# A change to a kernel

A Trainium2 kernel in raw Bass. Each change is traced through the code before it is run; then its result is given, and at the end why.

## The inputs

From the reference program:

~~~python
kernel_name = 'mk_gps_d2_gnn_r16_5f9f5f'
~~~

The reference program's inputs, by name, type and shape:

~~~text
x: float32 [6250, 256]
src: int32 [100000]
dst: int32 [100000]
L0_gnn_W: float32 [256, 256]
L0_mix_W_qkv: float32 [256, 384]
L0_mix_W_out: float32 [128, 256]
L0_mix_b_out: float32 [256]
L0_ffn_gate_w: float32 [256, 16]
L0_ffn_gate_b: float32 [16]
L0_ffn_w1: float32 [16, 256, 512]
L0_ffn_b1: float32 [16, 512]
L0_ffn_w2: float32 [16, 512, 256]
L0_ffn_b2: float32 [16, 256]
L0_ffn_gamma: float32 [256]
L0_ffn_beta: float32 [256]
L1_gnn_W: float32 [256, 512]
L1_gnn_b: float32 [256]
L1_mix_Wq: float32 [256, 256]
L1_mix_bq: float32 [256]
L1_mix_Wk: float32 [256, 256]
L1_mix_bk: float32 [256]
L1_mix_Wv: float32 [256, 256]
L1_mix_bv: float32 [256]
L1_mix_Wo: float32 [256, 256]
L1_mix_bo: float32 [256]
L1_mix_W1: float32 [256, 1024]
L1_mix_b1: float32 [1024]
L1_mix_W2: float32 [1024, 256]
L1_mix_b2: float32 [256]
L1_mix_ln1_g: float32 [256]
L1_mix_ln1_b: float32 [256]
L1_mix_ln2_g: float32 [256]
L1_mix_ln2_b: float32 [256]
L1_ffn_attention_mask: float32 [8, 1, 1, 256]
L1_ffn_wr: float32 [256, 1]
L1_ffn_br: float32 [1]
L1_ffn_w1: float32 [256, 1024]
L1_ffn_b1: float32 [1024]
L1_ffn_w2: float32 [1024, 256]
L1_ffn_b2: float32 [256]
~~~

## The kernel

This version passes the check below. Parts that the changes do not touch are left out, as marked.

~~~python
from contextlib import ExitStack
import concourse.bass as bass
from concourse import mybir
ALU = mybir.AluOpType
ACT = mybir.ActivationFunctionType
AX_X = mybir.AxisListType.X
F32 = mybir.dt.float32
F32R = mybir.dt.float32r
BF16 = mybir.dt.bfloat16
I32 = mybir.dt.int32
U32 = mybir.dt.uint32
RMAX = bass.bass_isa.ReduceOp.max
ds = bass.ds
P = 128
# ... lines 15 to 17 left out
T = -(-N_NODES // P)
# ... lines 19 to 21 left out
GE = 4
ET = 784
G = ET // GE
EDGES = ET * P
NO_EDGE = EDGES
KVW = 257
# ... lines 28 to 33 left out
HEAD = 32
# ... lines 35 to 43 left out
def after(eng, sem, n):
    if isinstance(n, int) and n <= 0:
        return
    eng.wait_ge(sem, n)
# ... lines 48 to 102 left out
class Scope:
    def __init__(self, nc, ctx, tag):
        self.nc, self.ctx, self.tag = nc, ctx, tag
    def sb(self, name, shape, dt=F32):
        return self.ctx.enter_context(self.nc.sbuf_tensor(f"{self.tag}_{name}", shape, dt))
    def bank(self, name, *shape):
        whole = self.ctx.enter_context(self.nc.psum_tensor(f"{self.tag}_{name}", [P, 512], F32))
        if not shape:
            return whole[:, :]
        if len(shape) == 1:
            return whole[:, 0:shape[0]]
        return whole[:, 0:shape[0] * shape[1]].rearrange("p (a b) -> p a b", b=shape[1])
    def banks(self, name, n, *shape):
        return [self.bank(f"{name}{i}", *shape) for i in range(n)]
    def sem(self, name):
        return self.nc.alloc_semaphore(f"{self.tag}_{name}")
# ... lines 119 to 165 left out
class Kernel:
# ... lines 167 to 187 left out
            self.before = s.sb("before", [P, P])
# ... lines 189 to 228 left out
                    self.att_Wo = s.sb("Wo", [P, KB, D])
                    self.att_b1 = s.sb("b1", [P, FB1])
                    self.att_vecs = {n: s.sb(n, [P, D]) for n in ("bo", "ln2_b", "gnn_b", "ln1_g", "ln1_b")}
                    self.run([self.combine_stage, self.attend_stage])
            self.run([self.select_stage])
    def run(self, stages):
        for f in stages:
            if self.left > 0:
                f()
                self.left -= 1
    def layer0_front(self):
        nc = self.nc
        with ExitStack() as ctx:
            s = self.scope(ctx, "l0")
            self.M = s.sb("M", [P, KB, D])
            self.W0 = s.sb("W0", [P, KB, 2 * D])
            self.dinv = s.sb("dinv", [P, T])
            self.srcI = s.sb("srcI", [P, ET], I32)
            self.dstF = s.sb("dstF", [P, ET])
            self.dst_lo = s.sb("dst_lo", [P, ET], BF16)
# ... lines 249 to 255 stand in the diff
        nc, io = self.nc, self.io
        X, XT = self.X, self.XT
        HE = 16
        AHEAD = 13
        NX = T - AHEAD
        NH = 4
        NS = 4
        PAIRS = T // 2
        NE = 14
        S = NX - 2 * NE
        LATE = NE - NH
        early = list(range(LATE, NE)) + list(range(LATE))
        XC = 7
        GP = G // 2
        LOW = P // 2
        HIGH = ROWS // LOW
        assert ET == HE * T and NX % 2 == 0 and T % 2 == 1
        with ExitStack() as ctx:
            s = self.scope(ctx, "front")
            dst_i = s.sb("dst_i", [P, ET], I32)
# ... lines 276 to 281 left out
            dst_rows = s.sb("dst_rows", [GP, 2 * GE * P], I32)
# ... lines 283 to 303 left out
            deg_bank = s.bank("deg")
# ... lines 305 to 307 left out
            h_ps = s.banks("h_ps", NH, 2, D)
            names = """consts_in edges_in rows_in src_in x_in w_in zero_ready zeroed cols reach_ready reach_out reach_in hot_ready hot_used
                deg_chain spread_ready halves_ready deg_done inv_ready stats_ready var_ready sd_ready rstd_ready shift_ready xn_ready turned_ready xt_kept h_done raw_kept raw_ready hs_ready"""
            (consts_in, edges_in, rows_in, src_in, x_in, w_in, zero_ready, zeroed, cols, reach_ready, reach_out, reach_in, hot_ready, hot_used,
# ... lines 312 to 315 left out
            with nc.Block() as block:
                @block.sync
                def _(sp):
                    sp.dma_start(dst_i[:, :], io["dst_cols"]).then_inc(edges_in, 16)
                    sp.dma_start(self.iota[:, :], io["iota"]).then_inc(edges_in, 16)
# ... lines 321 to 385 left out
                def _(act):
                    def apply(t, p):
                        after(act, shift_ready, t + 1)
                        after(act, turned_ready, t - 1)
                        nc.scalar.activation(xn[p][:, :], X[:, ds(t * D, D)], ACT.Identity, bias=shift[p][:, 0:1], scale=rs[p][:, 0:1]).then_inc(xn_ready, 1)
# ... lines 391 to 393 left out
                    def keep(j):
                        act.wait_ge(h_done, j + 1)
                        nc.scalar.copy(raw[j][:, :, :], h_ps[j % NH][:, :, :]).then_inc(raw_kept, 1)
                    def scale(i, n=2):
# ... lines 398 to 400 left out
                        for k in range(n):
                            nc.scalar.activation(hs[c][:, k, :], h_ps[i % NH][:, k, :], ACT.Copy, scale=self.dinv[:, 2 * i + k:2 * i + k + 1]).then_inc(hs_ready, 1)
# ... lines 403 to 416 left out
                    for i in range(AHEAD // 2):
# ... lines 418 to 423 left out
                        scale(NE + i)
# ... lines 425 to 427 left out
                    scale(NE + AHEAD // 2)
                    copy_xt(T - 1, 0)
                    for i in range(NE + AHEAD // 2 + 1, PAIRS):
                        scale(i)
                    scale(PAIRS, 1)
                @block.vector
                def _(dve):
# ... lines 435 to 441 left out
                    nc.vector.tensor_copy(iota_2[:, :, :], self.iota[:, :].unsqueeze(2).broadcast_to([P, P, 2]))
# ... lines 443 to 445 left out
                    def in_pairs(cols, t, n):
                        return cols[:, ds(HE * t, HE)].rearrange("p (c k) -> p c k", k=2).unsqueeze(2).broadcast_to([P, HE // 2, n, 2])
                    def low(t, p):
                        after(dve, hot_used, t - 1)
                        nc.vector.tensor_tensor(lo_hot[p][:, :, :, :], in_pairs(dst_lo, t, LOW), iota_2[:, 0:LOW, :].unsqueeze(1).broadcast_to([P, HE // 2, LOW, 2]), ALU.is_equal).then_inc(hot_ready, 1)
                    def high(t, p):
                        nc.vector.tensor_tensor(hi_hot[p][:, :, :, :], in_pairs(dst_hi, t, HIGH), iota_2[:, 0:HIGH, :].unsqueeze(1).broadcast_to([P, HE // 2, HIGH, 2]), ALU.is_equal).then_inc(hot_ready, 1)
# ... lines 453 to 473 left out
                    def scale(m):
# ... lines 475 to 479 left out
                        for k in range(2):
                            last = nc.vector.tensor_scalar(raw[i][:, k, :], (raw[i] if i < LATE else h_ps[i % NH])[:, k, :],
# ... lines 482 to 493 left out
                    nc.vector.tensor_tensor(self.dinv[:, :], inv[:, :], has[:, :], ALU.mult).then_inc(deg_chain, 1)
                    dve.wait_ge(deg_chain, 4)
                    scale(0)
                    scale(1)
                    for i in range(1, AHEAD // 2):
                        for k in range(2):
                            norms(2 * i + k, k, i)
                        scale(2 * i)
                        scale(2 * i + 1)
                    norms(AHEAD - 1, 0, AHEAD // 2)
                    for m in range(AHEAD // 2 * 2, NE):
                        scale(m)
                    dve.wait_ge(rows_in, 16)
                    by_group = dst_rows[:, :].rearrange("p (c e) -> p c e", c=2)
                    for k, op in enumerate((ALU.min, ALU.max)):
                        nc.vector.tensor_reduce(reach[:, k, :], by_group, AX_X, op).then_inc(reach_ready, 1)
                    dve.wait_ge(src_in, 16)
                    link(nc.vector.tensor_scalar(part[:, :], self.srcI[:, :], 127, None, ALU.bitwise_and))
                    link(nc.vector.tensor_copy(self.src_lo[:, :], part[:, :]))
                    link(nc.vector.tensor_scalar(part[:, :], self.srcI[:, :], 7, None, ALU.logical_shift_right))
                    link(nc.vector.tensor_copy(self.src_hi[:, :], part[:, :]))
# ... lines 515 to 521 stand in the diff
                        after(pe, hot_ready, 2 * t + 2)
                        for c in range(HE):
                            last = nc.tensor.matmul(by_half, lo_hot[p][:, c // 2, :, c % 2], hi_hot[p][:, c // 2, :, c % 2],
                                                    start=(isinstance(t, int) and t == 0 and c == 0),
                                                    stop=(isinstance(t, int) and t == T - 1 and c == HE - 1))
                        last.then_inc(hot_used, 1)
                    def turn(t, p):
                        after(pe, xn_ready, t + 1)
                        after(pe, xt_kept, t - 1)
                        for b in range(KB):
                            last = nc.tensor.transpose(turned[p][:, b, :], xn[p][:, b * P:(b + 1) * P], self.ident[:, :])
                        last.then_inc(turned_ready, 1)
                    def project(t):
                        i = t // 2
                        pe.wait_ge(xt_kept, t + 1)
                        if t % 2 == 0:
                            if NH <= i < NE:
                                pe.wait_ge(raw_kept, i - NH + 1)
                            elif NE <= i < NE + NH:
                                pe.wait_ge(raw_ready, early.index(i - NH) + 1)
                            elif i >= NE + NH:
                                pe.wait_ge(hs_ready, 2 * (i - NH - NE + 1))
                        for c in range(KB):
                            last = nc.tensor.matmul(h_ps[i % NH][:, t % 2, :], XT[:, c, t * P:(t + 1) * P], self.W0[:, c, 0:D],
# ... lines 546 to 562 left out
                        project(i - S)
                    for k in range(2):
                        turn(NX - 2 + k, k)
                    pe.wait_ge(halves_ready, 1)
                    pe.wait_ge(spread_ready, 2)
                    nc.tensor.matmul(deg[:, :], spread_low[:, LOW:3 * LOW], halves[:, 0, :], start=True, stop=False)
                    nc.tensor.matmul(deg[:, :], spread_low[:, 0:2 * LOW], halves[:, 1, :], start=False, stop=True).then_inc(deg_done, 1)
                    project(2 * NE)
                    project(2 * NE + 1)
                    for i in range(AHEAD // 2):
                        for k in range(2):
                            turn(NX + 2 * i + k, k)
                        for k in range(2):
                            project(2 * (NE + i + 1) + k)
                    turn(T - 1, 0)
                    for t in range(2 * (NE + AHEAD // 2 + 1), T):
                        project(t)
    def gather_stage(self):
        nc, io = self.nc, self.io
        X = self.X
# ... lines 583 to 589 stand in the diff
        PT = 2 * GE
        PAIRS = G // 2
        with ExitStack() as ctx:
            s = self.scope(ctx, "gcn")
            msg = [self.XN[:, i * GE * D:(i + 1) * GE * D].rearrange("p (c d) -> p c d", d=D) for i in range(NB)]
            hot = [s.sb(f"hot{i}", [P, GE, P]) for i in range(NH // 2)]
            lo_hot = [s.sb(f"lo_hot{i}", [P, P, PT], BF16) for i in range(NS // 2)]
            hi_eq = [s.sb(f"hi_eq{i}", [P, T, PT], BF16) for i in range(2)]
            hi_hot = [s.sb(f"hi_hot{i}", [P, T, PT], BF16) for i in range(NS // 2)]
            seen_sb = [s.sb(f"seen_sb{i}", [P, PT * T], I32) for i in range(2)]
            tile_no = [s.sb(f"tile_no{i}", [P, PT * T]) for i in range(2)]
            last_seen = s.sb("last_seen", [P, PT * T])
            last_tile = s.sb("last_tile", [P, PT * T])
            bits = lo_hot[0][:, :, :].rearrange("p n c -> p (n c)").bitcast(I32)[:, 0:PT * T]
            steps = s.sb("steps", [P, 2])
            rest = self.XN[:, NB * GE * D:]
            two_of = lambda i: rest[:, 2 * G * i:2 * G * (i + 1)].rearrange("p (k g) -> p k g", k=2)
            one_of = lambda i: rest[:, G * i:G * (i + 1)]
            scale, tile_f, mask, reach_f = [two_of(i) for i in range(4)]
            taken = 2 * G
            for i in range(NH // 2):
                hot.append(rest[:, taken:taken + GE * P].rearrange("p (c n) -> p c n", n=P))
                taken += GE * P
            for i in range(NS // 2):
                lo_hot.append(rest[:, taken:taken + P * PT // 2].bitcast(BF16).rearrange("p (n c) -> p n c", c=PT))
                taken += P * PT // 2
                hi_hot.append(rest[:, taken:taken + T * PT // 2].bitcast(BF16).rearrange("p (n c) -> p n c", c=PT))
                taken += T * PT // 2
# ... lines 618 to 622 left out
            assert NB * GE * D + taken <= T * KVW
# ... lines 624 to 635 left out
            b_out = self.W0[0:1, 0, D:2 * D]
            less_max = s.sb("less_max", [1, P])
            chunk_max = s.sb("chunk_max", [P, NC])
            key_max = s.sb("key_max", [P, 1])
            k_sum = s.sb("k_sum", [P, 1])
            k_inv = s.sb("k_inv", [P, 1])
            tile_i = two_of(4).bitcast(I32)
            of_tile = two_of(5)[0:T, :, :]
            least, width, narrow = [one_of(i) for i in (12, 13, 14)]
            last_one, moved = [one_of(i) for i in (12, 13)]
            least_i = one_of(15).bitcast(I32)
            dinv_t = rest[0:T, 16 * G:16 * G + P]
            spare = [h[0:1, :, :].rearrange("p c n -> p (c n)") for h in hot[1:4]]
            row_of = lambda i: spare[i // 2][:, G * (i % 2):G * (i % 2 + 1)]
            wide, tiles, pairs, upto = [row_of(i) for i in range(4)]
            rank, zero_row = [rest[0:1, 16 * G + P + G * i:16 * G + P + G * (i + 1)] for i in range(2)]
            column = s.sb("column", [1, G], I32)
            wide_tab = s.sb("wide_tab", [1, G, 4], I32)
            n_wide = s.sb("n_wide", [1, 1], I32)
            tile_base = s.sb("tile_base", [P, T])
# ... lines 656 to 661 stand in the diff
            ctx_ps = tab_bank[:, 0:P + 1]
            side = s.bank("side")
            sides = [side, tab_bank]
            tile_no_in = s.sem("tile_no_in")
            w_in = s.sem("w_in")
            b_in = s.sem("b_in")
            chunk_done = s.sem("chunk_done")
            chunk_taken = s.sem("chunk_taken")
            max_turned = s.sem("max_turned")
            max_ready = s.sem("max_ready")
            ones_ready = s.sem("ones_ready")
            xt_ready = s.sem("xt_ready")
            kv_done = s.sem("kv_done")
            kv_taken = s.sem("kv_taken")
            ctx_ready = s.sem("ctx_ready")
            ctx_chain = s.sem("ctx_chain")
            qc_done = s.sem("qc_done")
            m_done = s.sem("m_done")
            add_done = s.sem("add_done")
            attended = s.sem("attended")
# ... lines 682 to 686 left out
            hot_ready = s.sem("hot_ready")
            src_hot = s.sem("src_hot")
            hi_ready = s.sem("hi_ready")
            summed = s.sem("summed")
            added = s.sem("added")
# ... lines 692 to 695 left out
            lasts_kept = s.sem("lasts_kept")
# ... lines 697 to 704 left out
            def edge_tiles(g):
                return -(-N_EDGES // P) - GE * g if isinstance(g, int) and g == G - 1 else GE
# ... lines 707 to 719 left out
            with nc.Block() as block:
                @block.sync
                def _(sp):
                    for i in range(2):
                        sp.dma_start(tile_no[0][:, i * GE * T:(i + 1) * GE * T], io["tile_no"][i]).then_inc(tile_no_in, 16)
# ... lines 725 to 732 left out
                def _(act):
                    act.wait_ge(tile_no_in, 32)
                    act.wait_ge(step_ready, 2)
                    nc.scalar.activation(tile_no[1][:, :], tile_no[0][:, :], ACT.Identity, bias=steps[:, 0:1]).then_inc(tile_no_ready, 1)
                    def place(h, k):
                        after(act, src_hot, 2 * h + 2)
                        after(act, seen_ready, h - NS + 1)
                        nc.scalar.activation(hi_hot[k % NS][:, :, :], hi_eq[k % 2][:, :, :], ACT.Copy, scale=self.spot).then_inc(hi_ready, 1)
                    def keep_seen(h, k):
                        after(act, seen_ready, h + 1)
                        after(act, lasts_kept, 2 * (h - 1))
                        nc.scalar.copy(seen_sb[k % 2][:, :].bitcast(F32), seen[k % NP][:, :]).then_inc(seen_copied, 1)
                    def next_tiles(h, k):
                        after(act, lasts_kept, 2 * h + 2)
                        nc.scalar.activation(tile_no[k % 2][:, :], tile_no[k % 2][:, :], ACT.Identity, bias=steps[:, 1:2]).then_inc(tile_no_ready, 1)
# ... lines 748 to 798 left out
                def _(pool):
                    for g in range(G):
                        b = g % NB
                        after(pool, summed, g - NG + 1)
                        for c in range(edge_tiles(g)):
                            nc.gpsimd.indirect_dma_start(msg[b][:, c, :], None, self.h_table,
                                                         bass.IndirectOffsetOnAxis(self.srcI[:, GE * g + c:GE * g + c + 1], 0)).then_inc(msg_in[b], 16)
                    def gather(g, first, end, off, no):
                        pool.wait_ge(summed, G)
                        after_alone(pool, self.passed, wide_summed, first + off + 1)
                        nc.gpsimd.tensor_copy(wide_idx[:, :], self.srcI[:, ds(GE * g, GE)]).then_inc(wide_idx_ready, 1)
                        after_alone(pool, self.passed, wide_idx_ready, no + 1)
                        for c in range(GE):
                            nc.gpsimd.indirect_dma_start(msg[0][:, c, :], None, self.h_table,
                                                         bass.IndirectOffsetOnAxis(wide_idx[:, c:c + 1], 0)).then_inc(wide_in, 16)
                    wide_groups(pool, gather, wide_count(pool))
                @block.vector
                def _(dve):
                    n = [0]
                    def link(ins):
# ... lines 819 to 824 stand in the diff
                    nc.vector.memset(last_seen[:, :], 0.0)
                    nc.vector.memset(last_tile[:, :], 0.0)
                    nc.vector.memset(zero_row[:, :], 0.0)
                    nc.vector.tensor_scalar(tile_base[:, :], self.iota[:, 0:T], float(P), None, ALU.mult)
                    link(nc.vector.tensor_scalar(tile_i[:, :, :], self.reach[:, :, :], 7, None, ALU.logical_shift_right))
                    link(nc.vector.tensor_copy(tile_f[:, :, :], tile_i[:, :, :]))
                    nc.vector.tensor_scalar(of_tile[:, 0, :], tile_f[0:T, 0, :], self.place_no[0:T, :], None, ALU.is_equal)
                    nc.vector.tensor_scalar(of_tile[:, 1, :], tile_f[0:T, 0, :], self.place_no[0:T, :], -1.0, ALU.subtract, ALU.is_equal)
                    dve.wait_ge(turned, 1)
                    nc.vector.tensor_copy(dinv_t[:, :], tab[0:T, 0, 0:P]).then_inc(dinv_t_ready, 1)
                    nc.vector.tensor_copy(reach_f[:, :, :], self.reach[:, :, :])
                    link(nc.vector.tensor_scalar(least_i[:, :], self.reach[:, 0, :], P - 1, None, ALU.bitwise_and))
                    link(nc.vector.tensor_copy(least[:, :], least_i[:, :]))
                    link(nc.vector.tensor_tensor(width[:, :], reach_f[:, 1, :], reach_f[:, 0, :], ALU.subtract))
                    link(nc.vector.tensor_scalar(narrow[:, :], width[:, :], float(P), None, ALU.is_lt))
                    link(nc.vector.scalar_tensor_tensor(mask[:, 0, :], least[:, :], self.place_no, narrow[:, :], ALU.is_le, ALU.mult))
                    link(nc.vector.tensor_tensor(mask[:, 1, :], narrow[:, :], mask[:, 0, :], ALU.subtract))
                    dve.wait_ge(tab_done, 1)
                    link(nc.vector.tensor_tensor(scale[:, :, :], tab[:, :, :], mask[:, :, :], ALU.mult))
                    link(nc.vector.tensor_scalar(last_one[:, :], tile_f[:, 0, :], T - 1.0, None, ALU.is_equal))
                    link(nc.vector.tensor_tensor(moved[:, :], scale[:, 0, :], last_one[:, :], ALU.mult))
                    link(nc.vector.tensor_tensor(scale[:, 0, :], scale[:, 0, :], moved[:, :], ALU.subtract))
                    link(nc.vector.tensor_tensor(scale[:, 1, :], scale[:, 1, :], moved[:, :], ALU.add))
                    nc.vector.tensor_scalar(column[:, :], tile_f[0:1, 0, :], T - 2.0, float(D), ALU.min, ALU.mult)
                    nc.vector.tensor_scalar(wide[:, :], narrow[0:1, :], -1.0, 1.0, ALU.mult, ALU.add)
                    link(nc.vector.tensor_tensor(tiles[:, :], tile_f[0:1, 1, :], tile_f[0:1, 0, :], ALU.subtract))
                    link(nc.vector.scalar_tensor_tensor(pairs[:, :], tiles[:, :], 1.0, wide[:, :], ALU.add, ALU.mult))
                    nc.vector.tensor_tensor_scan(rank[:, :], wide[:, :], zero_row[:, :], 0.0, ALU.add, ALU.add)
                    link(nc.vector.tensor_tensor_scan(upto[:, :], pairs[:, :], zero_row[:, :], 0.0, ALU.add, ALU.add))
                    nc.vector.tensor_copy(n_wide[:, :], rank[:, G - 1:G])
                    nc.vector.tensor_tensor(wide_tab[:, :, 3], rank[:, :], wide[:, :], ALU.subtract)
                    nc.vector.tensor_copy(wide_tab[:, :, 0], tile_f[0:1, 0, :])
                    nc.vector.tensor_tensor(wide_tab[:, :, 1], tile_f[0:1, 0, :], pairs[:, :], ALU.add)
# ... lines 858 to 863 stand in the diff
                        if b % 2 == 1:
                            return
# ... lines 866 to 886 stand in the diff
                        h, k = NB // 2 * q + b // 2, b // 2
                        after(dve, seen_copied, h + 1)
# ... lines 889 to 895 stand in the diff
                    def add_attention(t, p, n, m):
                        after(dve, add_done, n)
                        after(dve, added, m)
                        x = X[:, ds(t * D, D)]
                        nc.vector.tensor_tensor(x, x, sides[p][:, 0:D], ALU.add).then_inc(attended, 1)
                    def turn(q, b, done=0):
                        late = (NB * q + b - LAG, (b - LAG) % NB, q + (b - LAG) // NB)
                        have = not isinstance(q, int) or late[0] >= 0
                        ahead = not isinstance(q, int) or NB * q + b < G
                        if have:
                            columns(*late)
                        if ahead:
                            sources(NB * q + b, b, q)
                            targets(NB * q + b, b, q)
                        if have:
                            add_up(*late, done)
                            last_edges(*late)
                    for g in range(CHUNKED * NB):
                        turn(g // NB, g % NB)
                        if 2 <= g < NC + 2:
# ... lines 916 to 937 left out
                    with dve.Fori(ATT, PLAIN) as q:
                        for b in range(NB):
                            t = NK * (q - ATT) + sum(x < b for x in SLOTS)
                            turn(q, b, t + 1)
                            if b in SLOTS:
                                add_attention(t, SLOTS.index(b) % 2, t + 2, 2 * (NB * q + b - LAG + 1))
                    add_attention(T - 1, 0, T + 1, 2 * (NB * PLAIN - LAG))
# ... lines 945 to 951 left out
                    for g in range(G - LAG, G):
                        last_edges(g, g % NB, g // NB)
                    dve.wait_ge(lasts_kept, 2 * PAIRS)
                    link(nc.vector.tensor_scalar(bits[:, :], last_seen[:, :].bitcast(I32), 23, None, ALU.logical_shift_right))
                    link(nc.vector.scalar_tensor_tensor(last_seen[:, :], last_tile[:, :], 256.0, bits[:, :], ALU.mult, ALU.add))
                    nc.vector.tensor_reduce(self.last_edge[:, :], last_seen[:, :].rearrange("p (c t) -> p t c", c=PT), AX_X, ALU.max)
                    for g in range(G - LAG, G):
                        columns(g, g % NB, g // NB)
                        add_up(g, g % NB, g // NB)
                    dve.wait_ge(added, 2 * G)
                    def add_wide(g, first, end, off, no):
                        with dve.Fori(first, end) as j:
                            after(dve, wide_summed, j + off + 1)
                            nc.vector.tensor_scalar(iota_j[:, :], self.iota[:, :], tile_base[:, ds(j, 1)], None, ALU.add).then_inc(wide_base, 1)
                            after(dve, wide_base, j + off + 1)
                            nc.vector.tensor_tensor(hot[0][:, :, :], self.dstF[:, ds(GE * g, GE)].unsqueeze(2).broadcast_to([P, GE, P]),
                                                    iota_j[:, :].unsqueeze(1).broadcast_to([P, GE, P]), ALU.is_equal).then_inc(wide_hot, 1)
                            after(dve, wide_summed, j + off + 2)
                            nc.vector.scalar_tensor_tensor(X[:, ds(j * D, D)], acc[0][:, :], self.dinv[:, ds(j, 1)], X[:, ds(j * D, D)],
                                                           ALU.mult, ALU.add).then_inc(wide_added, 1)
                            after(dve, wide_added, j + off + 1)
                    for ready in (wide_base, wide_hot, wide_added):
                        dve.sem_inc(ready, T)
                    wide_groups(dve, add_wide, n_groups)
                @block.tensor
                def _(pe):
                    pe.sem_inc(wide_summed, T + 1)
                    nc.tensor.transpose(tab[0:T, 0, 0:P], self.dinv[:, :], self.ident[:, :]).then_inc(turned, 1)
                    pe.wait_ge(dinv_t_ready, 1)
                    nc.tensor.matmul(tab[:, :, :], dinv_t[:, :], of_tile[:, :, :], start=True, stop=True).then_inc(tab_done, 1)
                    def sum_up(g, b, q):
# ... lines 983 to 991 stand in the diff
                        after(pe, lasts_kept, 2 * (h - NP + 1))
                        for c in range(PT):
                            last = nc.tensor.matmul(seen[k % NP][:, c * T:(c + 1) * T], lo_hot[k % NS][:, :, c], hi_hot[k % NS][:, :, c], start=True, stop=True)
                        last.then_inc(seen_ready, 1)
                    def groups(q, n):
                        for b in range(n):
                            sum_up(NB * q + b, b, q)
                            if b % 2 == 1:
                                see(NB // 2 * q + b // 2, b // 2)
                    def key_chunk(c):
                        w = min(CW, N_NODES - c * CW)
                        after(pe, chunk_taken, c - 1)
                        for b in range(KB):
                            last = nc.tensor.matmul(sides[c % 2][:, 0:w], wk(b), self.XT[:, b, c * CW:c * CW + w], start=(b == 0), stop=(b == KB - 1))
                        last.then_inc(chunk_done, 1)
                    def keys_and_values(n, p, rows):
                        after(pe, xt_ready, n)
                        after(pe, kv_taken, n - 1)
                        for b in range(KB):
                            nc.tensor.matmul(side[0:rows, 0:2 * P], xt[p][:, b, 0:rows], self.W0[:, b, D:2 * D], start=(b == 0), stop=False)
# ... lines 1012 to 1070 left out
                    def sum_wide(g, first, end, off, no):
                        after_alone(pe, self.passed, wide_in, 16 * GE * (no + 1))
                        with pe.Fori(first, end) as j:
                            after(pe, wide_hot, j + off + 1)
                            for c in range(GE):
                                last = nc.tensor.matmul(acc[0][:, :], hot[0][:, c, :], msg[0][:, c, :], start=(c == 0), stop=(c == GE - 1))
                            last.then_inc(wide_summed, 1)
                    pe.wait_ge(added, 2 * G)
# ... lines 1079 to 1103 left out
    def busy(self, bank, count):
        ones = self.ones[:, :].bitcast(BF16)
        for _ in range(count):
            self.nc.tensor.matmul(bank[:, :].rearrange("p (k n) -> p k n", k=2), ones[:, 0:P], ones.unsqueeze(1).broadcast_to([P, 2, 2 * P]), start=True, stop=True)
    def gate(self):
        nc, io = self.nc, self.io
        X = self.X
        XN = self.XN
# ... lines 1112 to 1117 left out
        with ExitStack() as ctx:
# ... lines 1119 to 1121 left out
            iota = s.sb("iota", [P, P])
# ... lines 1123 to 1138 left out
            before = s.sb("before", [P, P], BF16)
# ... lines 1140 to 1169 left out
            list_bank = s.bank("list_ps")
            list_ps = list_bank[:, 0:2 * MAX_TILES].rearrange("p (k n) -> p k n", k=2)
            column_ps = s.bank("column_ps")
# ... lines 1173 to 1182 left out
            with nc.Block() as block:
                @block.sync
                def _(sp):
                    sp.dma_start(iota[:, :], io["iota"]).then_inc(consts_in, 16)
# ... lines 1187 to 1200 left out
                def _(act):
# ... lines 1202 to 1204 left out
                    def apply(t):
                        act.wait_ge(shift_ready, t // CT + 1)
                        nc.scalar.activation(XN[:, KVW * t:KVW * t + D], X[:, D * t:D * t + D], ACT.Identity, bias=shift[:, t:t + 1], scale=rs[:, t:t + 1]).then_inc(xn_ready, 1)
# ... lines 1208 to 1220 left out
                    for c in by_act:
                        h = high[c % HB][:, :, :, :, :].rearrange("p i k n u -> p i k (n u)")
                        act.wait_ge(high_ready, c + 1)
                        nc.scalar.activation(h[:, :, 1, :], h[:, :, 0, :], ACT.Copy, scale=self.place_no).then_inc(high_by_act, 1)
                @block.vector
                def _(dve):
# ... lines 1227 to 1249 left out
                    of_all = lambda v: v.unsqueeze(1).broadcast_to(each)
                    of_tile = lambda v: v.unsqueeze(2).broadcast_to(each)
# ... lines 1252 to 1260 left out
                    def equal(c, k):
                        if 0 <= c < C:
                            dve.wait_ge(chosen, CH * c + 2 + 6 * k)
                            nc.vector.tensor_tensor(marked[:, :, :], (less if k else logits)[:, :, :], of_tile(top_v[:, k, tiles_in(c)]), ALU.is_equal).then_inc(chosen, 1)
# ... lines 1265 to 1272 left out
                    def choose(c, k):
                        if 0 <= c < C:
                            dve.wait_ge(chosen, CH * c + 5 + 6 * k)
                            nc.vector.tensor_tensor(pick[:, c, k, :, :], of_all(early[:, :]), of_tile(number[:, :]), ALU.is_equal).then_inc(chosen, 1)
# ... lines 1277 to 1284 left out
                    def carry(c):
                        if 0 <= c < C:
                            dve.wait_ge(chosen, CH * c + 13)
                            with nc.allow_low_precision(reason="whole numbers up to T"):
                                nc.vector.tensor_reduce(taken[:, c + 1, CT, :], taken[:, c, :, :].rearrange("p t e -> p e t"), AX_X, ALU.add).then_inc(chosen, 1)
                    def own(c):
                        if 0 <= c < C:
                            dve.wait_ge(ranked, c + 1)
                            after(dve, placed, PL * c)
                            nc.vector.tensor_tensor(own_rank[:, :, :, :], pick[:, c, :, :, :], rank_ps[c % 2][:, :, :].unsqueeze(1).broadcast_to([P, 2, CT, E]), ALU.mult).then_inc(placed, 1)
# ... lines 1295 to 1317 left out
                    def mark(c, j):
                        if 0 <= c < C:
                            dve.wait_ge(placed, PL * c + 6)
                            for i in range(j, PC, CT):
                                last = nc.vector.tensor_scalar(tables[:, c, i, :], iota_b[:, :], lane[:, c, i:i + 1], float(CT * c + j + 1), ALU.is_equal, ALU.mult)
# ... lines 1323 to 1334 left out
                    nc.vector.tensor_scalar(early[:, :], iota[:, 0:E], -1.0, float(E), ALU.mult, ALU.add).then_inc(ready, 1)
                    nc.vector.tensor_copy(iota_b[:, :], iota[:, :]).then_inc(ready, 1)
                    nc.vector.tensor_copy(iota_2[:, :, :], iota[:, 0:MAX_TILES].unsqueeze(2).broadcast_to([P, MAX_TILES, 2])).then_inc(ready, 1)
# ... lines 1338 to 1399 left out
                    link(nc.vector.tensor_tensor(start_each, pick[:, :, :, :, :].rearrange("p c k t e -> p (c k t) e"),
                                                 start_b[:, :].unsqueeze(1).broadcast_to([P, 2 * T, E]), ALU.mult), 6)
# ... lines 1402 to 1404 left out
                    for c in range(C):
                        after(dve, high_used, c - HB + 1)
                        pairs = [P, PC // 2, MAX_TILES, 2]
                        nc.vector.tensor_tensor(high[c % HB][:, :, 0, :, :], tile_of[:, c, :].rearrange("p (i u) -> p i u", u=2).unsqueeze(2).broadcast_to(pairs),
                                                iota_2[:, :, :].unsqueeze(1).broadcast_to(pairs), ALU.is_equal).then_inc(high_ready, 1)
# ... lines 1410 to 1428 left out
                def _(pe):
# ... lines 1430 to 1442 left out
                    def rank(c):
# ... lines 1444 to 1449 left out
                        nc.tensor.matmul(ranks[:, :, :], ones[:, :], taken[:, c, CT:CT + 1, :].broadcast_to([P, CT, E]), start=False, stop=True).then_inc(ranked, 1)
# ... lines 1451 to 1476 left out
    def experts(self, s):
# ... lines 1478 to 1480 left out
        if True:
# ... lines 1482 to 1498 left out
            turned = s.bank("turned", KB, P)
            hid_ps = s.banks("hid_ps", 2, FB0 // 2, P)
            y_bank = s.bank("y_ps")
# ... lines 1502 to 1520 left out
            with nc.Block() as block:
# ... lines 1522 to 1631 left out
                def _(dve):
# ... lines 1633 to 1648 left out
                    link(nc.vector.tensor_scalar(no_edge[:, :], self.last_edge[:, :], 0.0, float(NO_EDGE), ALU.is_equal, ALU.mult))
# ... lines 1650 to 1719 left out
    def combine_stage(self):
        nc, io = self.nc, self.io
        X, XT = self.X, self.XT
        XN = self.XN
        with ExitStack() as ctx:
# ... lines 1725 to 1749 left out
            u_bank = s.bank("u_ps")
            u_ps = u_bank[:, 0:D]
            z_ps = s.bank("z_ps", D)
            acc = s.banks("acc", KB, KVW)
# ... lines 1754 to 1786 left out
            with nc.Block() as block:
                @block.sync
                def _(sp):
# ... lines 1790 to 1795 left out
                    sp.dma_start(self.sel_iota[:, :], io["iota"]).then_inc(self.search_in, 16)
# ... lines 1797 to 1833 left out
                def _(act):
# ... lines 1835 to 1850 left out
                    def normalise(t, p, h):
# ... lines 1852 to 1854 left out
                        nc.scalar.activation(xn[p][:, :], X[:, ds(t * D, D)], ACT.Identity, bias=offset[:, 0:1], scale=norm_b.rs[:, 0:1]).then_inc(xn_ready, 1)
                    staggered(act, [(4, copies), (5, z_row), (3, normalise), (4, key)])
                    act.wait_ge(acc_done, T)
                    nc.scalar.copy(sums[:, 1, :], acc[1][:, 0:D]).then_inc(sums_kept, 1)
                    nc.scalar.copy(k_sums[:, 1:2], acc[1][:, D:KVW]).then_inc(k_sums_ready, 1)
# ... lines 1860 to 1862 left out
                def _(dve):
# ... lines 1864 to 1881 left out
                    def scale(t, p, h):
# ... lines 1883 to 1915 left out
                    staggered(dve, [(5, add_own), (2, mix_first), (3, sums_b), (2, mix_second), (3, moments_b), (5, phi_q), (2, sums_a), (5, phi_k), (2, moments_a),
                                    (3, set_off), (2, scale), (4, key_bias), (2, add_mixture)])
                    dve.wait_ge(acc_done, T)
                    nc.vector.tensor_copy(sums[:, 0, :], acc[0][:, 0:D]).then_inc(sums_kept, 1)
                    nc.vector.tensor_copy(k_sums[:, 0:1], acc[0][:, D:KVW]).then_inc(k_sums_ready, 1)
# ... lines 1921 to 1935 left out
                def _(pe):
                    pe.wait_ge(self.comb_in, 112)
                    for b in range(KB):
                        last = nc.tensor.transpose(z_ps[:, b * P:(b + 1) * P], bq[:, b:b + 1].broadcast_to([P, P]), self.ident[:, :])
# ... lines 1940 to 1948 left out
                    def sum_kv(t, p, h):
# ... lines 1950 to 1953 left out
                        for b in range(KB):
                            last = nc.tensor.matmul(acc[b][:, :], k_phi[p][0:rows, b * P:(b + 1) * P], XN[0:rows, ds(t * KVW, KVW)], start=first, stop=stop)
                        last.then_inc(acc_done, 1)
                    def project(t, p, h):
# ... lines 1958 to 1966 left out
                        for half, (bank, read) in enumerate(((u_ps, u_added), (z_ps, z_ready))):
                            after(pe, read, t)
                            for b in range(KB):
                                last = nc.tensor.matmul(bank[:, :], xt[p][:, b, :], W[:, b, half * D:(half + 1) * D], start=(b == 0), stop=(b == KB - 1))
# ... lines 1971 to 1979 left out
                    for b in range(KB):
                        last = nc.tensor.transpose(u_ps[:, b * P:(b + 1) * P], k_sums[:, b:b + 1].broadcast_to([P, P]), self.ident[:, :])
# ... lines 1982 to 1992 left out
    def attend_stage(self):
        nc, io = self.nc, self.io
        X, XT = self.X, self.XT
        XN = self.XN
        NH = D // HEAD
        with ExitStack() as ctx:
# ... lines 1999 to 2011 left out
            total = s.sb("total", [P, NH])
            den = s.sb("den", [P, NH])
            z = s.sb("z", [P, NH])
# ... lines 2015 to 2026 left out
            o_ps = s.bank("o_ps", KB, P)
            wo_ps = s.bank("wo_ps", D)
            xp_ps = s.bank("xp_ps", KB, P)
            hid_ps = s.banks("hid_ps", 2, FB1 // 2, P)
            f_ps = s.bank("f_ps", D)
# ... lines 2032 to 2044 left out
            with nc.Block() as block:
# ... lines 2046 to 2117 left out
                def _(dve):
# ... lines 2119 to 2128 left out
                    def divide(t, p, h):
                        after(dve, z_ready, t + 1)
                        after(dve, o_turned, t)
                        nc.vector.tensor_tensor(o[:, :].rearrange("p (h e) -> p h e", e=HEAD), q_phi[:, ds(t * D, D)].rearrange("p (h e) -> p h e", e=HEAD),
                                                z[:, :].unsqueeze(2).broadcast_to([P, NH, HEAD]), ALU.mult).then_inc(o_ready, 1)
# ... lines 2134 to 2256 left out
    def select_stage(self):
        nc, io = self.nc, self.io
        with ExitStack() as ctx:
# ... lines 2260 to 2265 left out
            br, iota = self.sel_br, self.sel_iota
# ... lines 2267 to 2306 left out
            NB = 4
# ... lines 2308 to 2316 left out
            total = s.bank("total")
            ranks = s.bank("ranks")
# ... lines 2319 to 2326 left out
            added = s.sems("added", NB)
            with nc.Block() as block:
                @block.sync
                def _(sp):
# ... lines 2331 to 2336 left out
                    for b in range(NB):
                        sp.wait_ge(added[b], 16 * ((KT - b + NB - 1) // NB))
                @block.gpsimd
                def _(pool):
# ... lines 2341 to 2348 left out
                    def put(t):
                        rows = min(P, KEEP - t * P)
                        pool.wait_ge(yw_ready, t + 1)
                        nc.gpsimd.indirect_dma_start(self.out, bass.IndirectOffsetOnAxis(node[0:rows, t:t + 1], 0), yw[t % NB][0:rows, :], None,
                                                     compute_op=ALU.add).then_inc(added[t % NB], 16)
# ... lines 2354 to 2359 left out
                def _(act):
                    for c in range(0, TP, XC):
                        cs = slice(c // 2, (c + XC) // 2)
                        act.wait_ge(chain, LISTED + c // XC + 1)
                        nc.scalar.activation(node_part[:, cs, 0, :, :], tile_hot[:, cs, :, :], ACT.Copy, scale=self.place_no).then_inc(place_ready, 1)
# ... lines 2365 to 2379 left out
                def _(dve):
# ... lines 2381 to 2392 left out
                    def largest_digit(r, values, meanwhile=None):
                        for a, b in cuts:
                            every = [P, b - a, DIGITS, TS]
                            nc.vector.tensor_tensor(reached[:, a:b, :, :], w[:, :].rearrange("p (a t) -> p a t", t=TS)[:, a:b, :].unsqueeze(2).broadcast_to(every),
                                                    values.bitcast(F32).unsqueeze(1).unsqueeze(3).broadcast_to(every), ALU.is_ge).then_inc(part_ready, 1)
# ... lines 2398 to 2407 left out
                    def next_stem(r):
                        if r > 1:
                            link(nc.vector.tensor_tensor(value[:, :], value[:, :], digit[:, :], ALU.bitwise_xor))
                        if r + 1 < ROUNDS:
                            link(nc.vector.tensor_tensor(stem[:, :], value[:, :].broadcast_to([P, DIGITS]), self.digit_i[:, r + 1, :], ALU.bitwise_xor))
                    link(nc.vector.tensor_tensor(trial[:, :], value[:, :].broadcast_to([P, DIGITS]), self.digit_i[:, 1, :], ALU.bitwise_xor))
                    largest_digit(1, trial[:, :], next_stem)
                    for r in range(2, ROUNDS):
                        link(nc.vector.tensor_tensor(trial[:, :], stem[:, :], digit[:, :].broadcast_to([P, DIGITS]), ALU.bitwise_xor))
# ... lines 2417 to 2420 left out
                    nc.vector.tensor_scalar(kinds[:, 1, :], w[:, :], threshold, None, ALU.is_equal).then_inc(kinds_ready, 1)
                    nc.vector.memset(zero[:, :], 0.0)
                    nc.vector.tensor_copy(iota_bf[:, :], iota[:, :])
                    nc.vector.tensor_copy(iota_2[:, :, :], iota[:, :].unsqueeze(2).broadcast_to([P, P, 2]))
# ... lines 2425 to 2444 left out
                    for c in range(0, TP, XC):
                        ts = slice(c, c + XC)
                        cs = slice(c // 2, (c + XC) // 2)
                        in_pairs = lambda v, n: v.rearrange("p (c u) -> p c u", u=2).unsqueeze(2).broadcast_to([P, XC // 2, n, 2])
                        to_all = lambda n: iota_2[:, 0:n, :].unsqueeze(1).broadcast_to([P, XC // 2, n, 2])
                        nc.vector.tensor_tensor(lane_hot[:, cs, :, :], in_pairs(place_b[:, 0, ts], P), to_all(P), ALU.is_equal)
                        link(nc.vector.tensor_tensor(tile_hot[:, cs, :, :], in_pairs(place_b[:, 1, ts], KT), to_all(KT), ALU.is_equal))
# ... lines 2452 to 2466 left out
                    def scale(t, b, q):
                        after(dve, y_ready, t + 1)
                        after(dve, w_ready, t + 1)
                        after(dve, added[b], 16 * q)
                        nc.vector.tensor_scalar(yw[b][:, :], y[b % 2][:, :], w_kept[:, ds(t, 1)], None, ALU.mult).then_inc(yw_ready, 1)
                    staggered(dve, [(2, bias), (0, weigh), (0, weight), (2, scale)], KT, NB)
# ... lines 2473 to 2518 left out
def _layout(inputs):
# ... lines 2520 to 2564 left out
    a["iota"] = np.broadcast_to(p.astype(np.float32), (P, P)).copy()
# ... lines 2566 to 2577 left out
    tile_no = np.repeat(np.arange(2 * GE, dtype=np.float32), T).reshape(2, 1, GE * T)
    a["tile_no"] = np.broadcast_to(tile_no, (2, P, GE * T)).copy()
    a["bit"] = np.broadcast_to((np.uint32(1) << np.arange(31, -1, -1, dtype=np.uint32)).view(np.int32), (P, 32)).copy()
# ... lines 2581 to 2593 left out
~~~

## The check

Each version is built for the chip and then run in the instruction-level simulator with its race detector on. The run must end, and the outputs must be finite and agree with the reference within bounds. A version can fail by a data race, a semaphore race, a deadlock, NaN or inf, wrong values, a read of memory that it has not written, or a refusal by the build. The simulator fills memory that was never written with NaN and refuses most reads of bytes that still belong to an earlier tile.

## Change 1, to the kernel above

~~~diff
--- before.py
+++ after.py
@@ -249,7 +249,6 @@
             self.src_lo = s.sb("src_lo", [P, ET], BF16)
             self.src_hi = s.sb("src_hi", [P, ET], BF16)
             self.reach = s.sb("reach", [P, 2, G], I32)
-            self.iota_8 = s.sb("iota_8", [P, P, 8], BF16)
             self.iota = s.sb("iota", [P, P])
             self.run([self.front_stage, self.gather_stage])
     def front_stage(self):
@@ -515,7 +514,6 @@
                     link(nc.vector.tensor_scalar(part[:, :], dst_i[:, :], 127, None, ALU.bitwise_and))
                     link(nc.vector.tensor_copy(self.dst_lo[:, :], part[:, :]))
                     nc.vector.tensor_copy(self.dstF[:, :], dst_i[:, :])
-                    nc.vector.tensor_copy(self.iota_8[:, :, :], self.iota[:, :].unsqueeze(2).broadcast_to([P, P, 8]))
                 @block.tensor
                 def _(pe):
                     def count_in(t, p):
@@ -583,7 +581,9 @@
         NB = 8
         NG = 4
         NH = 8
-        NA = 4
+        NA = 3
+        BANK = (0, 1, 2, 0, 1, 2, 0, 1)
+        APART = (2, 2, 5, 3, 3, 3, 3, 3)
         NS = 4
         NP = 2
         LAG = 4
@@ -656,6 +656,8 @@
             iota_j = hot[1][:, 0, :]
             wide_idx = s.sb("wide_idx", [P, GE], I32)
             acc = s.banks("acc", NA, D)
+            numbers = s.bank("numbers", P)
+            numbers_ready = s.sem("numbers_ready")
             seen = s.banks("seen", NP, PT * T)
             tab_bank = s.bank("tab")
             tab = tab_bank[:, 0:2 * G].rearrange("p (k g) -> p k g", k=2)
@@ -819,6 +821,7 @@
                         ins.then_inc(chain, 1)
                         n[0] += 1
                         dve.wait_ge(chain, n[0])
+                    nc.vector.tensor_copy(numbers[:, :], self.iota[:, :]).then_inc(numbers_ready, 1)
                     nc.vector.memset(values[:, P:P + 1], 1.0).then_inc(ones_ready, 1)
                     nc.vector.memset(steps[:, 0:1], float(PT)).then_inc(step_ready, 1)
                     nc.vector.memset(steps[:, 1:2], 2.0 * PT).then_inc(step_ready, 1)
@@ -858,6 +861,7 @@
                     link(nc.vector.tensor_tensor(tiles[:, :], upto[:, :], pairs[:, :], ALU.subtract))
                     link(nc.vector.scalar_tensor_tensor(wide_tab[:, :, 2], tiles[:, :], float(T), tile_f[0:1, 0, :], ALU.add, ALU.subtract))
                     cols = [None]
+                    dve.wait_ge(numbers_ready, 1)
                     def columns(g, b, q):
                         cols[0] = dve.value_load(column[0:1, ds(g, 1)], min_val=0, max_val=(T - 2) * D)
                     def sources(g, b, q):
@@ -866,21 +870,21 @@
                         h, k = NB // 2 * q + b // 2, b // 2
                         after(dve, seen_ready, h - NS + 1)
                         nc.vector.tensor_tensor(lo_hot[k % NS][:, :, :], self.src_lo[:, ds(PT * h, PT)].unsqueeze(1).broadcast_to([P, P, PT]),
-                                                self.iota_8[:, :, :], ALU.is_equal).then_inc(src_hot, 1)
+                                                numbers[:, :].unsqueeze(2).broadcast_to([P, P, PT]), ALU.is_equal).then_inc(src_hot, 1)
                         after(dve, hi_ready, h - 1)
                         nc.vector.tensor_tensor(hi_eq[k % 2][:, :, :], self.src_hi[:, ds(PT * h, PT)].unsqueeze(1).broadcast_to([P, T, PT]),
-                                                self.iota_8[:, 0:T, :], ALU.is_equal).then_inc(src_hot, 1)
+                                                numbers[:, 0:T].unsqueeze(2).broadcast_to([P, T, PT]), ALU.is_equal).then_inc(src_hot, 1)
                     def targets(g, b, q):
                         after(dve, summed, g - NH + 1)
                         nc.vector.tensor_tensor(hot[b % NH][:, :, :], self.dst_lo[:, ds(GE * g, GE)].unsqueeze(2).broadcast_to([P, GE, P]),
-                                                self.iota[:, :].unsqueeze(1).broadcast_to([P, GE, P]), ALU.is_equal).then_inc(hot_ready, 1)
+                                                numbers[:, :].unsqueeze(1).broadcast_to([P, GE, P]), ALU.is_equal).then_inc(hot_ready, 1)
                     def add_up(g, b, q, seen_so_far=0):
                         after(dve, summed, g + 1)
                         after(dve, added, 2 * g)
                         after(dve, attended, seen_so_far)
                         for k in range(2):
                             x = X[:, ds(cols[0] + k * D, D)]
-                            nc.vector.scalar_tensor_tensor(x, acc[b % NA][:, :], scale[:, k, ds(g, 1)], x, ALU.mult, ALU.add).then_inc(added, 1)
+                            nc.vector.scalar_tensor_tensor(x, acc[BANK[b]][:, :], scale[:, k, ds(g, 1)], x, ALU.mult, ALU.add).then_inc(added, 1)
                     def last_edges(g, b, q):
                         if b % 2 == 1:
                             return
@@ -889,7 +893,7 @@
                         after_alone(dve, self.passed, lasts_kept, 2 * h)
                         nc.vector.copy_predicated(last_seen[:, :], seen_sb[k % 2][:, :], seen[k % NP][:, :]).then_inc(lasts_kept, 1)
                         after_alone(dve, self.passed, tile_no_ready, h)
-                        nc.vector.copy_predicated(last_tile[:, :], seen_sb[k % 2][:, :], tile_no[k % 2][:, :]).then_inc(lasts_kept, 1)
+                        nc.vector.copy_predicated(last_tile[:, :], seen[k % NP][:, :].bitcast(I32), tile_no[k % 2][:, :]).then_inc(lasts_kept, 1)
                     def chunk(c):
                         dve.wait_ge(chunk_done, c + 1)
                         nc.vector.tensor_reduce(chunk_max[:, c:c + 1], sides[c % 2][:, 0:min(CW, N_NODES - c * CW)], AX_X, ALU.max).then_inc(chunk_taken, 1)
@@ -983,9 +987,9 @@
                         n = edge_tiles(g)
                         after(pe, msg_in[b], 16 * GE * q + 16 * n)
                         after(pe, hot_ready, g + 1)
-                        after(pe, added, 2 * (g - NA + 1))
+                        after(pe, added, 2 * (g - APART[b] + 1))
                         for c in range(n):
-                            last = nc.tensor.matmul(acc[b % NA][:, :], hot[b % NH][:, c, :], msg[b][:, c, :], start=(c == 0), stop=(c == n - 1))
+                            last = nc.tensor.matmul(acc[BANK[b]][:, :], hot[b % NH][:, c, :], msg[b][:, c, :], start=(c == 0), stop=(c == n - 1))
                         last.then_inc(summed, 1)
                     def see(h, k):
                         after(pe, hi_ready, h + 1)
~~~

### Trace

**Step 1. The hunks in order.**
- 249: the SBUF tensor `self.iota_8` ([P, P, 8] BF16) goes.
- 515: the DVE copy that filled `iota_8` goes.
- 583: `NA` goes from 4 to 3, and `BANK` and `APART` are new tuples indexed by b = 0..7.
- 656: a new PSUM bank `numbers` (first P columns) and a semaphore `numbers_ready`.
- 819: DVE copies `self.iota` to `numbers` and increments `numbers_ready`.
- 858: DVE waits for `numbers_ready` before the group loop.
- 866: `sources` and `targets` read `numbers`, and `add_up` reads `acc[BANK[b]]`.
- 889: the second `copy_predicated` takes its mask from `seen[k % NP]` bitcast to I32.
- 983: `sum_up` waits for `added` at `2 * (g - APART[b] + 1)` and writes `acc[BANK[b]]`.

**Step 2. Does PSUM hold the banks?** In the gcn scope: acc 3, numbers 1, seen 2, tab 1, side 1. That makes 8, the number per partition, and it was 4+2+1+1 = 8 before. Each `bank` is [P, 512] F32, one 2 KiB bank. SBUF only shrinks.

**Step 3. Is anything left that reads `iota_8`?** The printed readers were the two in `sources`, and both are replaced. The deleted copy carried no increment, so no wait goes with it.

**Step 4. Who writes `numbers`, and is it ordered?** DVE writes it as 4-byte F32, which is legal in PSUM. `self.iota` arrives by DMA in the front block, and that block's DVE code already reads it. `dve.wait_ge(numbers_ready, 1)` stands before the first `turn`. The same-engine read after write is therefore closed by a semaphore. Only DVE touches this bank, so no other engine can collide on it.

**Step 5. Are the new operands legal?** `sources` pairs `self.src_lo` (SBUF) with `numbers` (PSUM), so only one tensor input is in PSUM. `targets` pairs `dst_lo` in SBUF with `numbers` in PSUM in the same way. The Trainium skill's PSUM page allows at most one PSUM tensor input per VectorE instruction. Outputs are in SBUF. The shapes are [P, P, 8], [P, T, 8] and [P, 4, P], with PT = 8, as before. Values 0..127 are exact in both dtypes.

**Step 6. The second `copy_predicated`.** The mask is now in PSUM and the data `tile_no` in SBUF, which is one PSUM input. `seen_sb` was a raw copy of `seen` through `bitcast(F32)`, so the nonzero pattern is the same. Could PE overwrite `seen` before this later read? `see(h)` waits for `lasts_kept` at `2 * (h - NP + 1)`, which with NP = 2 counts both copies of pair h-2. The read is protected. ACT's read of the bank ends before `seen_copied`, which DVE awaits.

**Step 7. Do `BANK` and `APART` agree?** The banks for b = 0..7 are 0,1,2,0,1,2,0,1.
- b = 0: bank 0 was last used by b = 6 of the previous q, distance 2.
- b = 1: bank 1 by b = 7, distance 2.
- b = 2: bank 2 by b = 5, distance 5.
- b = 3, 4, 5, 6, 7: by b = 0, 1, 2, 3, 4, distance 3 each.

The tuple is (2,2,5,3,3,3,3,3), so each wait covers exactly the group that last filled the bank. No overwrite follows from the mapping.

**Step 8. Can the waits be met in the steady loop?** DVE's `turn` for group g does `sources(g)`, `targets(g)`, `add_up(g-4)`, `last_edges(g-4)`.
First trips: g = 0, 1 and 2 have bounds -2, 0 and -4, all skipped. g = 3 needs added 2, meaning group 0, which DVE adds in turn 4. The add in turn 4 waits for summed 1 only, so that works.
Middle trip: g = 96 (b = 0) needs 2·95 = 190, meaning group 94, added in turn 98. Before that add, turn 98 issues `sources(98)` with h = 49, which waits for seen_ready 46. That needs `see(45)`, after `sum_up(91)`. `targets(98)` waits for summed 91. Both are behind PE's position. `last_edges(94)` in turn 98 needs `see(47)` after `sum_up(95)`. Group 95 (b = 7) needs group 92 added, which was done in turn 96. The steady loop moves, as far as these waits go.

**Step 9. Can they be met at the end?** G = 784/4 = 196 and LAG = 4. A `turn` with g up to 195 adds groups up to 191, so `added` stands at 384. Then DVE runs:
`for g in range(G - LAG, G): last_edges(g, g % NB, g // NB)`
`dve.wait_ge(lasts_kept, 2 * PAIRS)`
and only afterwards the loop with `add_up(g, g % NB, g // NB)` for 192..195.

PE on the last groups:
- 192: b = 0, needs 2·191 = 382, met.
- 193: b = 1, needs 2·192 = 384, met.
- 194: b = 2, needs 2·190 = 380, met.
- 195: b = 3, needs 2·(195-3+1) = 386. That is group 192 added, and `added` is 384.

Does DVE reach `add_up(192)` without `sum_up(195)`? `last_edges(192)` has h = 96 and needs `see(96)`, which comes before `sum_up(195)`, so it passes. `last_edges(193)` returns. `last_edges(194)` has h = 97 and waits for `seen_copied` 98. ACT's `keep_seen(97)` waits for `seen_ready` 98. That comes from `see(97, ...)`, which likely follows `sum_up(195)` on PE's in-order queue, as in the printed `groups`. `sum_up(195)` waits for added 386. The cycle would then be PE → DVE `add_up(192)` → DVE `last_edges(194)` → ACT → PE.

**Step 10. Could left-out lines break the cycle?** DVE lines 945 to 951 and PE's tail calls are not printed. An earlier `add_up(192)` there would repeat the one printed in the tail, and would disturb the exact count `2 * G`. The printed `groups` puts `see` after its second `sum_up`. The old wait for 195 was 2·(195-4+1) = 384, exactly what the turns deliver. The tail order likely depended on a distance of four.

**Step 11. Weighing.** The PSUM space, the new operands, the ordering of `numbers` and the bank distances all close. The tail likely does not: with three accumulators, group 195 needs group 192's bank emptied, and DVE empties it only after the last `see`, which likely follows group 195. If so, this holds on every schedule. No earlier fault was found, so a hang near the end of the gather stage is the forecast.

Verdict before the run: it deadlocks (chance of passing: 4 in 100).

### Result

The version deadlocked.

~~~text
DeadlockException: Deadlock detected!
simulate(): machine quiescent with 24 timeline(s) still parked — deadlock:
  Core 0: PE waits for DVE, DVE waits for PE.
  The program has branches, so an instruction said to be still to come may never run.
  Core 0: PE is stuck at I-7861 (Matmult, kernel.py:992): gcn_added (Sem181) is 24 and must be >= 26. DVE I-5672 (TensorScalarPtr, kernel.py:887) would add 1, but comes 19 instructions after I-5611, where DVE is stuck; 63 more instructions would add to it.
  Core 0: DVE is stuck at I-5611 (TensorScalarPtr, kernel.py:925): gcn_max_turned (Sem153) is 0 and must be >= 1. PE I-7876 (Matmult, kernel.py:1034) would add 1, but comes 13 instructions after I-7861, where PE i
~~~

## Trying a fix

PE stands in `sum_up` of group 15: b = 7, APART 3, so `2 * (15 - 3 + 1)` = 26. `added` is 24, groups 0 to 11, which is what `turn` 15 leaves with LAG 4. DVE has left those turns and waits at line 925 for `max_turned` 1, which PE adds 13 instructions after its blocked matmul. The cut message ends in PE's position. The old wait was 24; the APART wait set it off. Step 9's tail wait for group 195 is likewise one group short when the turns end. With LAG 4, four groups stay unadded at either boundary, so no mapping of three banks suffices. DVE must add before it leaves `turn`, with LAG no larger than the smallest APART, 2. Changing `turn` covers both places; `last_edges` keeps its delay of four, since ACT's left-out order likely relies on it.

~~~diff
--- before.py
+++ after.py
@@ -587,5 +587,5 @@
         NS = 4
         NP = 2
-        LAG = 4
+        LAG = 2
         PT = 2 * GE
         PAIRS = G // 2
@@ -905,4 +905,5 @@
                     def turn(q, b, done=0):
                         late = (NB * q + b - LAG, (b - LAG) % NB, q + (b - LAG) // NB)
+                        edges = (NB * q + b - LAG - 2, (b - LAG - 2) % NB, q + (b - LAG - 2) // NB)
                         have = not isinstance(q, int) or late[0] >= 0
                         ahead = not isinstance(q, int) or NB * q + b < G
@@ -914,5 +915,6 @@
                         if have:
                             add_up(*late, done)
-                            last_edges(*late)
+                        if not isinstance(q, int) or edges[0] >= 0:
+                            last_edges(*edges)
                     for g in range(CHUNKED * NB):
                         turn(g // NB, g % NB)
@@ -954,5 +956,5 @@
                     for g in range(G // NB * NB, G):
                         turn(g // NB, g % NB)
-                    for g in range(G - LAG, G):
+                    for g in range(G - LAG - 2, G):
                         last_edges(g, g % NB, g // NB)
                     dve.wait_ge(lasts_kept, 2 * PAIRS)
~~~

`turn` 15 now adds group 13, so `added` is 28 against 26; `turn` 195 adds group 193, so 388 against 386. Every APART is at least LAG. In the order of the printed `groups`, `sum_up(g - 2)` needs only the pair that `sources` already awaits through `hi_ready`. The printed attention counts follow LAG, and both tails cover their remaining groups. The risk is a left-out wait or ACT order tied to a LAG of 4, or a PE step that needs a later DVE turn. Chance of passing: 77 in 100.

The patched version deadlocked.

~~~text
DeadlockException: Deadlock detected!
simulate(): machine quiescent with 22 timeline(s) still parked — deadlock:
  Core 0: DVE waits for PE, PE waits for DVE.
  The program has branches, so an instruction said to be still to come may never run.
  Core 0: DVE is stuck at I-7414 (EventSemaphore, just before kernel.py:887): gcn_summed (Sem180) is 1
~~~

### A second try, on top of the first

The first fault is gone: DVE has left line 925 and the turns up to 15. The patch fell short at a later place. DVE now waits for `summed` just before line 887 in `add_up`; the printed count is cut after its first digit, and PE's position is cut off. With LAG 2, the add in `turn` g needs `sum_up(g - 2)`, where the kernel's add needed only `sum_up(g - 4)`. In the order of the printed `groups`, the waits of `sum_up` and `see` were all met by earlier turns, so PE is likely held by a left-out step that DVE serves only later. A repair through `LAG` has to add less eagerly and still free the bank where DVE leaves `turn` 15: group 15 needs group 12. LAG 3 is the largest delay that does so; `last_edges` stays at four.

~~~diff
--- before.py
+++ after.py
@@ -587,5 +587,5 @@
         NS = 4
         NP = 2
-        LAG = 2
+        LAG = 3
         PT = 2 * GE
         PAIRS = G // 2
@@ -905,5 +905,5 @@
                     def turn(q, b, done=0):
                         late = (NB * q + b - LAG, (b - LAG) % NB, q + (b - LAG) // NB)
-                        edges = (NB * q + b - LAG - 2, (b - LAG - 2) % NB, q + (b - LAG - 2) // NB)
+                        edges = (NB * q + b - LAG - 1, (b - LAG - 1) % NB, q + (b - LAG - 1) // NB)
                         have = not isinstance(q, int) or late[0] >= 0
                         ahead = not isinstance(q, int) or NB * q + b < G
@@ -956,5 +956,5 @@
                     for g in range(G // NB * NB, G):
                         turn(g // NB, g % NB)
-                    for g in range(G - LAG - 2, G):
+                    for g in range(G - LAG - 1, G):
                         last_edges(g, g % NB, g // NB)
                     dve.wait_ge(lasts_kept, 2 * PAIRS)
~~~

`turn` 15 adds group 12, giving exactly 26, and `turn` 195 adds group 192, giving 386. The final loop adds 193 to 195, and `last_edges` still handles each pair once. The new risk is b = 0 and 1: their distance of 2 makes `sum_up(g)` wait for `turn` g + 1, so a left-out DVE wait for later PE work would block. The step that held PE is also only inferred, so the outcome is open. Chance of passing: 45 in 100.

The patched version passed the check.

The run confirms LAG 3 with `last_edges` at four; it was not run on a chip. The patch cures the fault and keeps the three banks, but each add comes one turn sooner. The first try's "LAG no larger than the smallest APART, 2" is false: LAG 3 passes with `APART` 2 at b = 0 and 1. What held PE under LAG 2 was a guess at left-out lines. The separate delay of `last_edges` also rests on such a guess.

## Why change 1 failed

The deciding rule is code arithmetic: before a rendezvous at which DVE stops for a later result of PE, the adds already issued must include the group whose bank each group that PE must still sum reuses. For the group of the last turn, the bank distance must not be smaller than the lag of the adds; for a group n turns earlier it may be smaller by n. So group 193 passes under `LAG = 3` with a distance of 2: it needs group 191, and `turn` 195 has added group 192. It comes from the in-order queues. Distance four (`NA = 4`) with `LAG = 4` protected these lines before. These are real semaphore waits on in-order queues, so a chip would hang too (not run).

The LAG 2 run shows the opposite limit: a consumer that adds sooner also waits for its producer sooner, and both directions have to close. The printed lines do not show which step held PE there.

The trace in hindsight. The forecast was right, but the place was wrong: step 9 found the same shortage of one group at the tail, while the run stops at group 15. Step 8, "The steady loop moves", did not test where the chunked loop meets the left-out lines. Step 11, "a hang near the end of the gather stage", is false for the same reason. Step 9's tail rests on PE's tail calls, which are left out, and the failing run never reaches it. The patched version lacks that shortage, since its turns up to 195 add group 192. The result leaves the tail open in the failing version, and settles nothing against steps 2 to 7.

To carry over. When accumulator banks are reduced in a software-pipelined loop, look at every point where the consumer stops for another result of the producer, the middle rendezvous as well as the tail. For each group that the producer must sum before that result, check that the group whose bank it reuses has already been reduced there. Shorten the lag no further than those points ask, because an earlier add is also an earlier wait.
